# A change to a kernel

A Trainium2 kernel in raw Bass. Each change is traced through the code before it is run; then its result is given, and at the end why.

## The kernel

This version passes the check below. Parts that the changes do not touch are left out, as marked.

~~~python
from contextlib import ExitStack
import concourse.bass as bass
from concourse import mybir
F32 = mybir.dt.float32
BF16 = mybir.dt.bfloat16
U32 = mybir.dt.uint32
I32 = mybir.dt.int32
ALU = mybir.AluOpType
ACT = mybir.ActivationFunctionType
AX = mybir.AxisListType.X
P = 128
B, SEQ, D = 8, 256, 256
TILES = B * SEQ // P
KC = D // P
# ... lines 15 to 18 left out
MEM, SH, SD_ = 64, 4, 64
SVW = SD_ + 1
HID = 1024
E_ROUTED, E_ALL, EH = 8, 10, 128
FF = 512
SLOTS, E_SLOT_HID = 1024, 1024
# ... lines 25 to 59 left out
STAGES = list(PACKS)
# ... lines 61 to 72 left out
    at, out = 0, {}
# ... lines 74 to 93 left out
class Signals:
    def __init__(self, pool, stage, trips, lanes, **per):
        self.stage, self.trips, self.lanes, self.per = stage, trips, lanes, per
        at = {n: pool.called(stage, n) for n in per}
        self.sems = {n: pool.lanes(at[n], lanes) for n in per}
        self.base = {n: list(pool.raised[at[n]]) for n in per}
        for n, k in per.items():
            for lane in range(lanes):
                pool.raised[at[n]][lane] += trips * k
        self.ends = [pool.raised["done"][lane] for lane in (0, 1)]
    def up(self, name, lane=0):
        return self.sems[name][lane], 1
    def at(self, name, lane, trip, n):
        k = self.per[name]
        assert n <= k, (self.stage, name, n, k)
        return self.sems[name][lane], trip * k + (self.base[name][lane] + n)
class Chain:
    def __init__(self, eng, sig, lane, trip):
        self.eng, self.sig, self.lane, self.trip, self.n = eng, sig, lane, trip, 0
    def link(self, ins):
        self.n += 1
        ins.then_inc(*self.sig.up("dve_step", self.lane))
        self.eng.wait_ge(*self.sig.at("dve_step", self.lane, self.trip, self.n))
    def close(self):
        assert self.n == self.sig.per["dve_step"], (self.sig.stage, self.n)
# ... lines 119 to 123 left out
        self.tensor, self.size, self.at = tensor, size, 0
    def take(self, *shape, dt=None):
        n = 1
        for s in shape:
            n *= s
        words = n if dt is None else (n + 1) // 2
        ap = self.tensor[:, self.at:self.at + words]
        self.at += words
        assert self.at <= self.size, (self.at, self.size)
        if dt is not None:
            ap = ap.bitcast(dt)
        if len(shape) == 2:
            ap = ap.rearrange("p (a b) -> p a b", a=shape[0])
        if len(shape) == 3:
            ap = ap.rearrange("p (a b c) -> p a b c", a=shape[0], b=shape[1])
        return ap
def enter(k, eng, sig):
    for lane in (0, 1):
        if sig.base["done"][lane]:
            eng.wait_ge(sig.sems["done"][lane], sig.base["done"][lane])
    sem, value = k.loaded[sig.stage]
    if value:
        eng.wait_ge(sem, value)
def hold(k, eng, name):
    eng.sem_inc(k.held[name], 1)
def x_of(k, trip, lane, lanes=2):
    return k.x[:, bass.ts(trip * lanes + lane, 2), :]
# ... lines 151 to 154 left out
def w_of(k, stage, name, rows=None):
    at, n = k.pack[stage][name]
    ap = k.slot[stage][:, at:at + n]
    return ap if rows is None else ap.rearrange("p (r n) -> p r n", r=rows)
def row_of(k, stage, name):
    at, n = k.rows[stage][name]
    return k.slot[stage][0:1, at:at + n]
def spread_of(k, stage, name):
    at, n = k.spread[stage][name]
    return k.slot[stage][:, at:at + n]
def col_of(k, name, c=0, parts=P):
    at, _ = k.colpos[name]
    return k.cols[0:parts, at + c:at + c + 1]
# ... lines 168 to 171 left out
    at, n = k.maskpos[name]
# ... lines 173 to 185 left out
        ins = v.bn_stats(st[:, 6 * t:6 * t + 6], src[:, t, :])
# ... lines 187 to 189 left out
        ins = v.bn_aggr(st[:, 12 + 2 * t:14 + 2 * t], st[:, 6 * t:6 * t + 6])
# ... lines 191 to 194 left out
        ins = v.tensor_scalar(dst[:, t, :], src[:, t, :], st[:, 12 + 2 * t:13 + 2 * t], st[:, 18 + t:19 + t],
                              ALU.subtract, ALU.mult)
# ... lines 197 to 208 left out
    ch = Chain(dve, s.rest, 0, 0)
    for t in range(TILES):
        ins = v.bn_aggr(k.norm[:, t, :], k.stats[:, 6 * t:6 * t + 6])
# ... lines 212 to 215 left out
def ln_apply(k, trip, lane, lanes, dst):
    x, tiles = x_of(k, trip, lane, lanes), bass.ts(trip * lanes + lane, 2)
    norm, rstd = k.norm[:, tiles, :], k.rstd[:, tiles]
    for t in (0, 1):
        ins = k.nc.vector.tensor_scalar(dst[:, t, :], x[:, t, :], norm[:, t, 0:1], rstd[:, t:t + 1], ALU.subtract,
                                        ALU.mult)
    return ins
# ... lines 223 to 226 left out
def transpose_z_tensor(k, pe, sig, lane, trip, src, out):
    for c in range(KC):
        for t in (0, 1):
            ins = k.nc.tensor.transpose(out[:, (2 * c + t) * P:(2 * c + t + 1) * P], src[:, t, c * P:(c + 1) * P],
                                        k.ident[:, :])
    return ins
def products(k, out, pairs, row=None, start=True):
    n = len(pairs) + (row is not None)
    for i, (lhsT, rhs) in enumerate(pairs):
        ins = k.nc.tensor.matmul(out, lhsT, rhs, start=start and i == 0, stop=i == n - 1)
    if row is not None:
        ins = k.nc.tensor.matmul(out, k.ones[0:1, 0:out.shape[0]], row, start=False, stop=True)
    return ins
def proj_feature(k, out, w, src, cols, n):
    return products(k, out, [(w[:, c, cols:cols + n], src[:, c, :]) for c in range(KC)])
def proj_token(k, out, src, t, w, row=None, kc=KC):
# ... lines 243 to 255 left out
    buf.qT = c.take(HC, SEQ)
    buf.kT = c.take(HC, SEQ if a.causal else CTX)
    buf.v = c.take(nkb, H * a.vw)
    buf.s = c.take(4, 512)
    buf.probT = c.take(4, 512)
    buf.raw = c.take(HC, P)
    buf.o = c.take(2, H * a.width)
    buf.oT = c.take(H * a.width // P, SEQ)
    buf.m, buf.rec, buf.sums = c.take(H), c.take(H), c.take(H)
    if a.topk:
        buf.left = c.take(4, 512)
        buf.top = c.take(H, 4 * 8)
# ... lines 268 to 291 left out
    s_ps, s_sb, at = half_views(k, lane, a, buf, r, lo)
# ... lines 293 to 311 left out
    s_ps, s_sb, at = half_views(k, lane, a, buf, r, lo)
# ... lines 313 to 321 left out
    k.nc.scalar.activation(s_sb, s_sb, ACT.Exp, scale=a.scale).then_inc(*sig.up(a.p + "prob", lane))
# ... lines 323 to 369 left out
    at, n = chunks[0], len(chunks)
# ... lines 371 to 376 left out
        ins = k.nc.tensor.transpose(bank(k, lane, 1)[:, c * P:(c + 1) * P], buf.raw[:, c, :], k.ident[:, :])
# ... lines 378 to 381 left out
    at, n = 4 * chunks[0], 4 * len(chunks)
    e = a.width
    rec = buf.rec[:, 0:n]
# ... lines 385 to 396 left out
    for lane, r, before, other, turned in attention_units(a):
        buf = bufs[lane]
# ... lines 399 to 411 left out
    for lane, r, before, other, turned in attention_units(a):
# ... lines 413 to 421 left out
    for lane, r, before, other, turned in attention_units(a):
        ch, buf = chains[lane], bufs[lane]
# ... lines 424 to 449 left out
def out_tensor(k, pe, sig, lane, trip, a, buf, w, row, kc=KC):
    pe.wait_ge(*sig.at(a.p + "oT", lane, trip, 1))
    for t in (0, 1):
        ins = proj_token(k, bank(k, lane, 0)[:, t * D:(t + 1) * D], buf.oT, t * P, w, row, kc)
    ins.then_inc(*sig.up("out_ps", lane))
def residual_vector(k, dve, sig, lane, trip, i=0):
# ... lines 456 to 461 left out
    transpose_z_tensor(k, pe, sig, lane, trip, buf.z, bank(k, lane, 0)).then_inc(*sig.up("zT_ps", lane))
# ... lines 463 to 472 left out
def cross_qkv_tensor(k, pe, sig, lane, trip, a, buf, stage, n=""):
# ... lines 474 to 485 left out
        ins = k.nc.scalar.activation(buf.qT[:, c, :], bank(k, lane, c // 2)[:, c % 2 * SEQ:(c % 2 + 1) * SEQ],
                                     ACT.Identity, bias=col_of(k, bq, c))
# ... lines 488 to 504 left out
    for buf in bufs:
        buf.ctxT = c.take(KC, CTX)
# ... lines 507 to 509 left out
    sig = Signals(k.signals, stage, B // 2, 2, z=1, zT_ps=1, zT=1, ctx=1, qkv_ps=1, q=1, kv=1, oT_ps=1, oT=1,
                  out_ps=1, done=1, dve_step=k.steps[stage], **attention_signals(a), **more)
# ... lines 512 to 515 left out
        for lane, buf in enumerate(s.bufs):
            zT_tensor(k, pe, s.sig, lane, trip, buf)
        for lane, buf in enumerate(s.bufs):
# ... lines 519 to 522 left out
        for lane, buf in enumerate(s.bufs):
            oT_tensor(k, pe, s.sig, lane, trip, s.a, buf)
        for lane, buf in enumerate(s.bufs):
# ... lines 526 to 529 left out
        for lane, buf in enumerate(s.bufs):
            zT_scalar(k, act, s.sig, lane, trip, buf)
        for lane, buf in enumerate(s.bufs):
            q_scalar(k, act, s.sig, lane, trip, s.a, buf, s.stage + "_bq")
        attention_scalar(k, act, s.sig, trip, s.a, s.bufs)
        for lane, buf in enumerate(s.bufs):
# ... lines 536 to 541 left out
        for lane, buf in enumerate(s.bufs):
            ln_vector(k, dve, s.sig, lane, trip, buf)
        for lane, buf in enumerate(s.bufs):
            cross_kv_vector(k, dve, s.sig, lane, trip, s.a, buf, s.stage + "_bk")
        attention_vector(k, dve, s.sig, trip, chains, s.a, s.bufs)
        for lane, buf in enumerate(s.bufs):
            residual_vector(k, dve, s.sig, lane, trip)
        for ch in chains:
# ... lines 550 to 553 left out
        for lane, buf in enumerate(s.bufs):
# ... lines 555 to 557 left out
    buf = Bag(
        zT_all=c.take(KC, B * SEQ + MEM), z_all=c.take((TILES + 1) * D), swa_all=c.take((TILES + 1) * D),
        kT_mem=c.take(KC, MEM), v_mem=c.take(SH * SVW), dw1=c.take(KC, HID), dw2=c.take(HID // P, D),
        db1=c.take(HID // P), db2=c.take(D), keep=c.take(1))
    start = c.at
    buf.z, buf.zT, buf.st = c.take(2, D), c.take(KC, SEQ), c.take(22)
    buf.qT, buf.kT, buf.v = c.take(KC, SEQ), c.take(KC, SEQ), c.take(2, SH * SVW)
    buf.s, buf.probT, buf.o, buf.oT, buf.m = c.take(4, SEQ), c.take(2, 512), c.take(D), c.take(KC, P), c.take(8)
    c.at = start
    grad = Bag(zT=c.take(KC, P), z=c.take(D), sg=c.take(HID), a=c.take(HID), g=c.take(HID),
                           aT=c.take(HID // P, P), e=c.take(D), eT=c.take(KC, P))
    c.at = start
    mem = Bag(zT=c.take(KC, SEQ), swa=c.take(2, D), swaT=c.take(KC, SEQ), aT=c.take(HID // P, SEQ),
                          om=c.take(2, D), omT=c.take(KC, SEQ), g1=c.take(2, D), g2=c.take(2, D))
    buf.grad, buf.mem = grad, mem
# ... lines 573 to 577 left out
    first = dict(window)
    for name in ("s_ps", "s_sb", "prob", "probT_ps", "probT_a", "o_ps", "o", "oT_ps", "oT", "out_ps", "swa"):
        first[name] = 1
    for name in ("z", "z_kept", "zT_ps", "zT"):
        del first[name]
    sig = lambda trips, **per: Signals(k.signals, "L0_attn", trips, 1, **per)
    norms = norms_plan(k, "L0_attn")
    return Bag(
        buf=buf, norms=norms, first=Signals(k.signals, "L0_attn", 1, 2, done=1),
        window_mem=sig(1, dve_step=n["window_mem"], **first), window=sig(B, dve_step=n["window"], **window),
        grad_mem=sig(1, dve_step=n["grad_mem"], **gradient), grad=sig(TILES, dve_step=n["grad"], **gradient),
        update=sig(1, dve_step=n["update"], done=1),
# ... lines 590 to 607 left out
def window_tensor(k, pe, sig, buf, trip, mem=False):
    mm, tr = k.nc.tensor.matmul, k.nc.tensor.transpose
# ... lines 610 to 612 left out
        zT = buf.zT_all[:, :, B * SEQ:B * SEQ + MEM]
# ... lines 614 to 1164 left out
def L1_attn_scalar(k, act, s):
    sig = s.sig
    enter(k, act, sig)
    with act.Fori(0, sig.trips) as trip:
# ... lines 1169 to 1177 left out
        for lane, buf in enumerate(s.bufs):
            act.wait_ge(*sig.at("f_ps", lane, trip, 1))
            for c in range(FF // P):
                ins = k.nc.scalar.activation(buf.f[:, c, :],
                                             bank(k, lane, c // 2)[:, c % 2 * SEQ:(c % 2 + 1) * SEQ], ACT.Relu,
                                             bias=col_of(k, "L1_attn_ff1b", c))
# ... lines 1184 to 1214 left out
def two_attentions_plan(k):
    a, b = attention("self"), attention("cross", p="c_")
    c, bufs = lane_buffers(k)
    for buf in bufs:
        attention_buffers(c, a, buf)
        buf.second = Bag(zT=buf.zT, ctxT=c.take(KC, CTX), qT=buf.qT, kT=buf.kT, v=buf.v, s=buf.s,
                                     probT=buf.probT, raw=buf.raw, o=buf.o, oT=buf.oT, m=buf.m,
                         rec=buf.rec, sums=buf.sums)
        buf.ctxT = buf.second.ctxT
    norms = norms_plan(k, "L1_xattn")
    sig = Signals(k.signals, "L1_xattn", B // 2, 2, z=1, zT_ps=1, zT=1, ctx=1, qkv_ps=1, q=1, v_ps=1, kv=1, oT_ps=1,
                  oT=1, hT_ps=1, zT2=1, c_qkv_ps=1, c_q=1, c_kv=1, c_oT_ps=1, c_oT=1, out_ps=1, done=1,
                  dve_step=k.steps["L1_xattn"], **attention_signals(a), **attention_signals(b))
# ... lines 1228 to 1330 left out
def fp8_plan(k):
# ... lines 1332 to 1336 left out
    w = Bag(q=c.take(KC, D, dt=BF16), u=c.take(KC * D), power=c.take(KC * D), near=c.take(KC * D),
                        scale=c.take(1), **{n: c.take(2) for n in ("r", "rh", "rl", "sh", "sl", "e", "part", "r1", "r2")})
    norms = norms_plan(k, "L1_ffn")
    prep = Signals(k.signals, "L1_ffn", 1, 1, dve_step=k.steps["fp8_prep"], done=1)
    sig = Signals(k.signals, "L1_ffn", B // 2, 2, z=1, zT_ps=1, zT=1, q=1, out_ps=1, done=1,
                  dve_step=k.steps["L1_ffn"])
    return Bag(norms=norms, bufs=bufs, w=w, prep=prep, sig=sig)
def L1_ffn_tensor(k, pe, s):
    sig = s.sig
    enter(k, pe, sig)
    with pe.Fori(0, sig.trips) as trip:
        for lane, buf in enumerate(s.bufs):
            zT_tensor(k, pe, sig, lane, trip, buf)
        for lane, buf in enumerate(s.bufs):
# ... lines 1351 to 1353 left out
            ins.then_inc(*sig.up("out_ps", lane))
def L1_ffn_scalar(k, act, s):
    enter(k, act, s.sig)
    with act.Fori(0, s.sig.trips) as trip:
        for lane, buf in enumerate(s.bufs):
            act.wait_ge(*s.sig.at("zT_ps", lane, trip, 1))
            k.nc.scalar.activation(buf.zb.rearrange("p c t -> p (c t)"), bank(k, lane, 0), ACT.Copy)\
                .then_inc(*s.sig.up("zT", lane))
def L1_ffn_vector(k, dve, s):
# ... lines 1363 to 1370 left out
    v.tensor_tensor(w.scale, scalar_of(k, "s_in"), scalar_of(k, "s_k"), ALU.mult).then_inc(*s.prep.up("done"))
    ch.close()
    enter(k, dve, sig)
    with dve.Fori(0, sig.trips) as trip:
# ... lines 1375 to 1383 left out
        for lane, buf in enumerate(s.bufs):
            ch = chains[lane]
            x = x_of(k, trip, lane)
            dve.wait_ge(*sig.at("out_ps", lane, trip, 1))
# ... lines 1388 to 1430 left out
def group_tensor(k, pe, s, lane, trip, buf, g):
    mm, r = k.nc.tensor.matmul, g // 4
# ... lines 1433 to 1447 left out
def group_out_tensor(k, pe, s, lane, trip, buf, g):
    mm, prob = k.nc.tensor.matmul, s.prob[:, g % 2]
# ... lines 1450 to 1462 left out
def L2_attn_tensor(k, pe, s):
# ... lines 1464 to 1466 left out
    with pe.Fori(0, sig.trips) as trip:
        for lane, buf in enumerate(s.bufs):
# ... lines 1469 to 1471 left out
            transpose_z_tensor(k, pe, sig, lane, trip, buf.z, k.ps[:, 3 * lane, :]).then_inc(*sig.up("zT_ps", lane))
        for lane, buf in enumerate(s.bufs):
            pe.wait_ge(*sig.at("zT", lane, trip, 1))
            for i in (0, 1):
                proj_feature(k, k.ps[0:NH1, 3 * lane, i * SEQ:(i + 1) * SEQ], wqkv, buf.zT, i * NH1, NH1)
# ... lines 1477 to 1489 left out
        for lane, buf in enumerate(s.bufs):
# ... lines 1491 to 1493 left out
            for t in (0, 1):
                ins = products(k, k.ps[:, lane, t * D:(t + 1) * D],
                               [(buf.oT[0:NH1, 0, t * P:(t + 1) * P], w_of(k, st, "wout")[0:NH1, :])])
            ins.then_inc(*sig.up("out_ps", lane))
def L2_attn_scalar(k, act, s):
    sig, a = s.sig, k.nc.scalar.activation
    enter(k, act, sig)
    with act.Fori(0, sig.trips) as trip:
        for lane, buf in enumerate(s.bufs):
            act.wait_ge(*sig.at("zT_ps", lane, trip, 1))
            a(buf.zT.rearrange("p c t -> p (c t)"), k.ps[:, 3 * lane, :], ACT.Copy).then_inc(*sig.up("zT", lane))
        for lane, buf in enumerate(s.bufs):
            for g in range(GROUPS):
# ... lines 1507 to 1509 left out
                elif lane == 1:
                    act.wait_ge(*sig.at("pv_ps", 0, trip, GROUPS - 1 + g))
                a(s.prob[:, g % 2], k.ps[:, 3 * (g % 2):3 * (g % 2) + 3, :], ACT.Exp, scale=NH1 ** -0.5)\
# ... lines 1513 to 1520 left out
def L2_attn_vector(k, dve, s):
# ... lines 1522 to 1528 left out
    with dve.Fori(0, sig.trips) as trip:
        chains = [Chain(dve, sig, lane, trip) for lane in (0, 1)]
# ... lines 1531 to 1547 left out
            for pair in range(GROUPS // 2):
                dve.wait_ge(*sig.at("pv_ps", lane, trip, 2 * pair + 2))
                if pair == 0:
                    dve.wait_ge(*s.moved.at("rows", lane, trip, ROWS_DMAS * 16))
                v.tensor_copy(buf.raw[:, 2 * pair:2 * pair + 2, :].rearrange("p g t -> p (g t)"),
                              k.ps[:, 6 + pair % 2, :]).then_inc(*sig.up("raw", lane))
        for lane, buf in enumerate(s.bufs):
            ch = chains[lane]
            out, sums, rec = (buf.oT[0:NH1, i, :] for i in range(3))
            dve.wait_ge(*s.moved.at("heads", lane, trip, 2 * 4 * 16))
            ch.link(v.reciprocal(rec, sums))
            v.tensor_tensor(out, out, rec, ALU.mult).then_inc(*sig.up("oT", lane))
        for lane, buf in enumerate(s.bufs):
            ch = chains[lane]
            x = x_of(k, trip, lane)
            dve.wait_ge(*sig.at("out_ps", lane, trip, 1))
            v.tensor_tensor(x, x, k.ps[:, lane, :].rearrange("p (t d) -> p t d", t=2), ALU.add)\
                .then_inc(*sig.up("done", lane))
            ch.close()
SC = SLOTS // P
SH_HALF = SLOTS // 2
def slots_plan(k):
    c, bufs = lane_buffers(k, 1)
    buf = bufs[0]
# ... lines 1572 to 1585 stand in the diff
    ch.link(v.tensor_tensor(squares, src, src, ALU.mult))
    ch.link(v.tensor_reduce(st[:, 0:n], squares, AX, ALU.add))
    rsqrt(k, ch.link, st[:, n:2 * n], st[:, 0:n], st[:, 2 * n:3 * n])
    ch.link(v.tensor_scalar(st[:, n:2 * n], st[:, n:2 * n], 1e12, None, ALU.min))
# ... lines 1590 to 1597 stand in the diff
        for c in range(KC):
# ... lines 1599 to 1699 stand in the diff
    enter(k, dve, s.prep)
    norms_vector(k, dve, s.norms)
    rms_vector(k, ch, buf.slots, buf.slots, buf.out, buf.norm, SC).then_inc(*s.prep.up("se"))
    dve.wait_ge(*s.prep.at("seT", 0, 0, 1))
# ... lines 1704 to 1744 stand in the diff
        buf.zn = c.take(2, D)
        buf.a, buf.b, buf.c = c.take(KC, SEQ), c.take(KC, SEQ), c.take(KC, SEQ)
        buf.prod, buf.sum = c.take(KC, SEQ), c.take(KC, SEQ)
    ones = c.take(SEQ)
    norms = norms_plan(k, "L3_attn")
    prep = Signals(k.signals, "L3_attn", 1, 1, done=1)
    sig = Signals(k.signals, "L3_attn", B // 2, 2, z=1, zT_ps=1, zT=1, abc_ps=1, abc=1, o=1, out_ps=1, done=1,
                  dve_step=k.steps["L3_attn"])
    return Bag(norms=norms, bufs=bufs, ones=ones, prep=prep, sig=sig)
def L3_attn_tensor(k, pe, s):
    sig = s.sig
    enter(k, pe, sig)
    with pe.Fori(0, sig.trips) as trip:
        for lane, buf in enumerate(s.bufs):
            pe.wait_ge(*sig.at("z", lane, trip, 1))
            transpose_z_tensor(k, pe, sig, lane, trip, buf.zn, bank(k, lane, 3)).then_inc(*sig.up("zT_ps", lane))
        for lane, buf in enumerate(s.bufs):
            pe.wait_ge(*sig.at("zT", lane, trip, 1))
            for i, w in enumerate(("wa", "wb", "wc")):
                for c in range(KC):
                    ins = proj_feature(k, bank(k, lane, i)[:, c * SEQ:(c + 1) * SEQ], w_of(k, "L3_attn", w, KC),
                                       buf.zT, c * P, P)
            ins.then_inc(*sig.up("abc_ps", lane))
        for lane, buf in enumerate(s.bufs):
            pe.wait_ge(*sig.at("o", lane, trip, 1))
            for t in (0, 1):
                for c in range(KC):
                    ins = k.nc.tensor.transpose(bank(k, lane, 3)[:, (2 * t + c) * P:(2 * t + c + 1) * P],
                                                buf.b[:, c, t * P:(t + 1) * P], k.ident[:, :])
            ins.then_inc(*sig.up("out_ps", lane))
def L3_attn_scalar(k, act, s):
    sig, a = s.sig, k.nc.scalar.activation
    enter(k, act, sig)
    with act.Fori(0, sig.trips) as trip:
        for lane, buf in enumerate(s.bufs):
            act.wait_ge(*sig.at("zT_ps", lane, trip, 1))
            for c in range(KC):
                ins = a(buf.zT[:, c, :], bank(k, lane, 3)[:, c * SEQ:(c + 1) * SEQ], ACT.Identity,
                        bias=col_of(k, "L3_attn_be", c), scale=col_of(k, "L3_attn_g", c))
            ins.then_inc(*sig.up("zT", lane))
        for lane, buf in enumerate(s.bufs):
            act.wait_ge(*sig.at("abc_ps", lane, trip, 1))
            for i, (dst, fn, b) in enumerate(((buf.a, ACT.Sigmoid, "ba"), (buf.b, ACT.Identity, "bb"),
                                              (buf.c, ACT.Identity, "bc"))):
                for c in range(KC):
                    ins = a(dst[:, c, :], bank(k, lane, i)[:, c * SEQ:(c + 1) * SEQ], fn,
                            bias=col_of(k, "L3_attn_" + b, c))
            ins.then_inc(*sig.up("abc", lane))
def L3_attn_vector(k, dve, s):
# ... lines 1794 to 1798 left out
    with dve.Fori(0, sig.trips) as trip:
        chains = [Chain(dve, sig, lane, trip) for lane in (0, 1)]
        for lane, buf in enumerate(s.bufs):
            ch = chains[lane]
            dve.wait_ge(*sig.at("done", lane, trip, 0))
            hold(k, dve, "vector")
            ch.link(ln_apply(k, trip, lane, 2, buf.z))
            layernorm(k, ch, buf.z, buf.zn, buf.st).then_inc(*sig.up("z", lane))
        for lane, buf in enumerate(s.bufs):
            ch = chains[lane]
            flat = lambda ap: ap.rearrange("p c t -> p (c t)")
# ... lines 1810 to 1813 left out
            ch.link(v.tensor_scalar(flat(buf.a), flat(buf.prod), 1e-8, None, ALU.add))
            ch.link(v.reciprocal(flat(buf.a), flat(buf.a)))
            ch.link(v.tensor_tensor(flat(buf.a), flat(buf.b), flat(buf.a), ALU.mult))
# ... lines 1817 to 1819 left out
            for c in range(KC):
                ins = v.scalar_tensor_tensor(buf.b[:, c, :], buf.sum[:, c, :], col_of(k, "L3_attn_h0", c),
                                             buf.prod[:, c, :], ALU.add, ALU.mult)
            ch.link(ins)
            v.tensor_tensor(flat(buf.b), flat(buf.b), flat(buf.c), ALU.mult).then_inc(*sig.up("o", lane))
        for lane, buf in enumerate(s.bufs):
            ch = chains[lane]
            x = x_of(k, trip, lane)
            dve.wait_ge(*sig.at("out_ps", lane, trip, 1))
            ch.link(v.tensor_tensor(buf.z, buf.z, bank(k, lane, 3).rearrange("p (t d) -> p t d", t=2), ALU.add))
            v.tensor_tensor(x, x, buf.z, ALU.add).then_inc(*sig.up("done", lane))
            ch.close()
FW = 2 * HD
def features_plan(k):
    a = attention("cross", hd=FW, width=FW, scale=1.0 / 16.0)
# ... lines 1835 to 1839 left out
    sig = Signals(k.signals, "L3_xattn", B // 2, 2, z=1, zT_ps=1, zT=1, ctx=1, qkv_ps=1, q=1, kv=1, oT_ps=1, oT=1,
                  out_ps=1, done=1, dve_step=k.steps["L3_xattn"], **attention_signals(a))
# ... lines 1842 to 1868 left out
def L3_xattn_scalar(k, act, s):
    sig, a = s.sig, k.nc.scalar.activation
    enter(k, act, sig)
    with act.Fori(0, sig.trips) as trip:
        for lane, buf in enumerate(s.bufs):
            zT_scalar(k, act, sig, lane, trip, buf)
        for lane, buf in enumerate(s.bufs):
            act.wait_ge(*sig.at("qkv_ps", lane, trip, 1))
            a(buf.qT.rearrange("p c t -> p (c t)"), banks(k, lane, 0, 2).rearrange("p b f -> p (b f)"), ACT.Exp,
              scale=col_of(k, "sign"))
            a(buf.kT, bank(k, lane, 2).rearrange("p (c f) -> p c f", c=HC)[:, :, 0:CTX], ACT.Exp,
              scale=col_of(k, "sign"))
# ... lines 1881 to 1883 left out
            a(v[:, :, HD:2 * HD], v_ps, ACT.Exp, scale=-1.0).then_inc(*sig.up("q", lane))
# ... lines 1885 to 1899 left out
CYCLES = 3
GN = 4
def coupling_plan(k):
# ... lines 1903 to 1911 left out
    sig = Signals(k.signals, "L3_ffn", B // 2, 2, z=1, g_ps=GN, gT=GN, oT_ps=CYCLES, oT=CYCLES,
                  hid_ps=3 * CYCLES, hid=3 * CYCLES, tf_ps=CYCLES, tf=CYCLES, turn=CYCLES, done=1, stored=16,
                  dve_step=k.steps["L3_ffn"])
    return Bag(norms=norms, bufs=bufs, w=w, prep=prep, sig=sig)
def L3_ffn_tensor(k, pe, s):
    sig, mm, st = s.sig, k.nc.tensor.matmul, "L3_ffn"
# ... lines 1918 to 1920 left out
    with pe.Fori(0, sig.trips) as trip:
# ... lines 1922 to 1932 left out
        for lane, buf in enumerate(s.bufs):
            pe.wait_ge(*sig.at("gT", lane, trip, 2))
            products(k, bank(k, lane, 3)[0:64, 8:9], [(gc2, buf.g1)]).then_inc(*sig.up("g_ps", lane))
# ... lines 1936 to 1939 left out
        for i in range(CYCLES):
# ... lines 1941 to 1945 left out
            for lane, buf in enumerate(s.bufs):
# ... lines 1947 to 1949 left out
                ins.then_inc(*sig.up("hid_ps", lane))
            for lane, buf in enumerate(s.bufs):
                pe.wait_ge(*sig.at("hid", lane, trip, 3 * i + 1))
                proj_feature(k, bank(k, lane, 2)[:, 0:SEQ], cn2, buf.h1, 0, P).then_inc(*sig.up("hid_ps", lane))
            for lane, buf in enumerate(s.bufs):
                pe.wait_ge(*sig.at("hid", lane, trip, 3 * i + 2))
                products(k, bank(k, lane, 0)[0:64, 0:SEQ], [(cn3, buf.h2)]).then_inc(*sig.up("hid_ps", lane))
            for lane, buf in enumerate(s.bufs):
                pe.wait_ge(*sig.at("hid", lane, trip, 3 * i + 3))
# ... lines 1959 to 1963 left out
def L3_ffn_scalar(k, act, s):
    sig, a = s.sig, k.nc.scalar.activation
    enter(k, act, sig)
    with act.Fori(0, sig.trips) as trip:
        for lane, buf in enumerate(s.bufs):
            act.wait_ge(*sig.at("g_ps", lane, trip, 1))
            a(buf.gT, bank(k, lane, 3)[:, 0:KC], ACT.Copy).then_inc(*sig.up("gT", lane))
        for lane, buf in enumerate(s.bufs):
            act.wait_ge(*sig.at("g_ps", lane, trip, 2))
            a(buf.g1, bank(k, lane, 3)[:, 4:5], ACT.Gelu, bias=col_of(k, "L3_ffn_gb1")).then_inc(*sig.up("gT", lane))
        for lane, buf in enumerate(s.bufs):
            act.wait_ge(*sig.at("g_ps", lane, trip, 3))
            a(buf.g2b[0:64, :], bank(k, lane, 3)[0:64, 8:9].broadcast_to([64, P]), ACT.Gelu,
              bias=col_of(k, "L3_ffn_gb2", 0, 64)).then_inc(*sig.up("gT", lane))
# ... lines 1978 to 1981 left out
        for i in range(CYCLES):
            for lane, buf in enumerate(s.bufs):
                act.wait_ge(*sig.at("oT_ps", lane, trip, i + 1))
                a(buf.zT.rearrange("p c t -> p (c t)"), bank(k, lane, 0), ACT.Copy).then_inc(*sig.up("oT", lane))
            for lane, buf in enumerate(s.bufs):
                act.wait_ge(*sig.at("hid_ps", lane, trip, 3 * i + 1))
                for c in range(KC):
                    ins = a(buf.h1[:, c, :], bank(k, lane, 1)[:, c * SEQ:(c + 1) * SEQ], ACT.Gelu,
                            bias=col_of(k, "L3_ffn_cb1", c))
                ins.then_inc(*sig.up("hid", lane))
            for lane, buf in enumerate(s.bufs):
                act.wait_ge(*sig.at("hid_ps", lane, trip, 3 * i + 2))
                a(buf.h2, bank(k, lane, 2)[:, 0:SEQ], ACT.Gelu, bias=col_of(k, "L3_ffn_cb2"))\
                    .then_inc(*sig.up("hid", lane))
# ... lines 1996 to 2050 left out
def build(nc, a):
    ctx = ExitStack()
    with ctx:
        sb = lambda name, shape, dt=F32: ctx.enter_context(nc.sbuf_tensor(name, shape, dt))
# ... lines 2055 to 2064 left out
        slots = [sb(f"weights_{i}", [P, slot_size[i]]) for i in (0, 1)]
# ... lines 2066 to 2111 left out
        last = {st: (s[st].memory if st == "L0_attn" else s[st].sig) for st in STAGES}
# ... lines 2113 to 2118 left out
        def _(sp):
# ... lines 2120 to 2139 left out
            for tile, name in constants:
                dst = tile[:, :, :] if name == "ctxT" else tile[:, :]
                src = a[name].rearrange("(c p) t -> p c t", p=P) if name == "ctxT" else a[name][:, :]
# ... lines 2143 to 2337 left out
~~~

## The check

Each version is built for the chip and then run in the instruction-level simulator with its race detector on. The run must end, and the outputs must be finite and agree with the reference within bounds. A version can fail by a data race, a semaphore race, a deadlock, NaN or inf, wrong values, a read of memory that it has not written, or a refusal by the build. The simulator fills memory that was never written with NaN and refuses most reads of bytes that still belong to an earlier tile. The race detector takes semaphore waits and drains, with what follows from them, as order. Queue order serves between TensorE's matmuls and transposes, except in the row-tile case below; on another engine it does not order a compute instruction's write after an earlier compute instruction's read, whatever the distance. It also counts as data races, when nothing orders them, two engines on one PSUM bank and 32-partition quadrant, reads included; two matmuls from different row tiles of one tiling mode into one bank and quadrant; and two Pool instructions in which different Q7 cores both read or both write the same 16 partitions, the cores being counted from each operand's start partition. A wait on an engine's compute instruction covers its earlier compute instructions. Most reads of SBUF or PSUM bytes last written under another tensor's name are refused, padding included.

## Change 1, to the kernel above

~~~diff
--- before.py
+++ after.py
@@ -1572,14 +1572,16 @@
     buf.seT, buf.norm, buf.slots = c.take(KC, SLOTS), c.take(3 * SC), w_of(k, "L2_ffn", "slots", SC)
     buf.ex = c.take(SC, SEQ)
     buf.disp = c.take(2, SLOTS)
+    buf.l = c.take(2 * SLOTS)
+    buf.combT = c.take(SC, SEQ)
     buf.slotsT, buf.hT, buf.out = c.take(KC, SLOTS), c.take(E_SLOT_HID // P, SH_HALF), c.take(SC, D)
-    buf.m = c.take(4 * SC)
-    buf.zn = c.take(2, D)
+    buf.m, buf.rec = c.take(2 * SC + 4), c.take(2)
+    buf.zn, buf.sq = c.take(2, D), c.take(2, D)
     norms = norms_plan(k, "L2_ffn")
     prep = Signals(k.signals, "L2_ffn", 1, 1, se=1, seT_ps=1, seT=1, done=1, dve_step=k.steps["slots_prep"])
-    sig = Signals(k.signals, "L2_ffn", B, 1, z=1, zT_ps=1, zT=1, lT_ps=1, lmax=1, ex=1, disp=1, dispT_ps=1, dispT_a=1,
-                  dispT_v=1, slots_ps=1, slots=1, hid_ps=16, hid=16, proc_ps=2, proc=2, l_ps=1, cmax=1, comb=1,
-                  combT_ps=1, combT_a=1, combT_v=1, out_ps=1, done=1, dve_step=k.steps["L2_ffn"])
+    sig = Signals(k.signals, "L2_ffn", B, 1, z=1, zT_ps=1, zT=1, lT_ps=1, lmax=1, ex=1, l=1, l_ps=1, cmax=1, comb=1,
+                  disp=1, dispT_ps=1, dispT_a=1, dispT_v=1, slots_ps=1, slots=1, combT_ps=1, combT_a=1, combT_v=1,
+                  hid_ps=16, hid=16, proc_ps=2, proc=2, out_ps=1, done=1, dve_step=k.steps["L2_ffn"])
     return Bag(norms=norms, buf=buf, prep=prep, sig=sig)
 def rms_vector(k, ch, src, dst, squares, st, n):
     v = k.nc.vector
@@ -1590,8 +1592,111 @@
     for i in range(n):
         ins = v.tensor_scalar(dst[:, i, :], src[:, i, :], st[:, n + i:n + i + 1], float(D) ** 0.5, ALU.mult, ALU.mult)
     return ins
+def hidden_tensor(k, pe, s, e, half, first, last):
+    w1 = w_of(k, "L2_ffn", "w1", KC)
+    for j in range(first, last):
+        n = 8 * half + j
+        if n >= 2:
+            pe.wait_ge(*s.sig.at("hid", 0, e, n - 1))
+        elif n == 0:
+            pe.wait_ge(*s.sig.at("slots", 0, e, 1))
+        proj_feature(k, k.ps[:, 4 + j % 2, :], w1, s.buf.slotsT[:, :, half * 512:(half + 1) * 512], j * P, P)\
+            .then_inc(*s.sig.up("hid_ps"))
+def processed_tensor(k, pe, s, e, half, first, last):
+    w2 = w_of(k, "L2_ffn", "w2", E_SLOT_HID // P)
+    if first == 0:
+        pe.wait_ge(*s.sig.at("hid", 0, e, 8 * half + 8))
+        if half:
+            pe.wait_ge(*s.sig.at("proc", 0, e, 1))
+        else:
+            pe.wait_ge(*s.sig.at("done", 0, e, 0))
+    for n in range(first, last):
+        ins = products(k, k.ps[:, 6 + n // 2, n % 2 * D:(n % 2 + 1) * D],
+                       [(s.buf.hT[:, j, n * P:(n + 1) * P], w2[:, j, :]) for j in range(E_SLOT_HID // P)])
+    if last == 4:
+        ins.then_inc(*s.sig.up("proc_ps"))
+def combined_tensor(k, pe, s, e):
+    for name, n in (("proc", 2), ("combT_a", 1), ("combT_v", 1)):
+        pe.wait_ge(*s.sig.at(name, 0, e, n))
+    for t in (0, 1):
+        ins = products(k, k.ps[:, 6, t * D:(t + 1) * D],
+                       [(s.buf.combT[:, n, t * P:(t + 1) * P], s.buf.out[:, n, :]) for n in range(SC)])
+    ins.then_inc(*s.sig.up("out_ps"))
+def slot_zT_tensor(k, pe, s, f, first):
+    pe.wait_ge(*s.sig.at("z", 0, f, 1))
+    if not first:
+        pe.wait_ge(*s.sig.at("combT_a", 0, f, 0))
+        pe.wait_ge(*s.sig.at("combT_v", 0, f, 0))
+    transpose_z_tensor(k, pe, s.sig, 0, f, s.buf.zn, k.ps[:, 0, :]).then_inc(*s.sig.up("zT_ps"))
+def logits_tensor(k, pe, s, f):
+    pe.wait_ge(*s.sig.at("zT", 0, f, 1))
+    for n in range(SC):
+        ins = proj_feature(k, k.ps[:, n // 2, n % 2 * SEQ:(n % 2 + 1) * SEQ], s.buf.seT, s.buf.zT, n * P, P)
+    ins.then_inc(*s.sig.up("lT_ps"))
+def to_token_tensor(k, src, t):
+    for n in range(SC):
+        ins = k.nc.tensor.transpose(k.ps[:, 2 * t + n // 4, n % 4 * P:(n % 4 + 1) * P], src[:, n, t * P:(t + 1) * P],
+                                    k.ident[:, :])
+    return ins
+def logits_turn_tensor(k, pe, s, f):
+    pe.wait_ge(*s.sig.at("l", 0, f, 1))
+    pe.wait_ge(*s.sig.at("ex", 0, f, 1))
+    for t in (0, 1):
+        ins = to_token_tensor(k, s.buf.l.rearrange("p (n t) -> p n t", n=SC), t)
+    ins.then_inc(*s.sig.up("l_ps"))
+def dispatch_turn_tensor(k, pe, s, f):
+    pe.wait_ge(*s.sig.at("disp", 0, f, 1))
+    pe.wait_ge(*s.sig.at("comb", 0, f, 1))
+    for t in (0, 1):
+        ins = to_token_tensor(k, s.buf.ex, t)
+    ins.then_inc(*s.sig.up("dispT_ps"))
+def slots_tensor(k, pe, s, f):
+    pe.wait_ge(*s.sig.at("dispT_a", 0, f, 1))
+    pe.wait_ge(*s.sig.at("dispT_v", 0, f, 1))
+    for c in range(KC):
+        for half in (0, 1):
+            ins = products(k, k.ps[:, 2 * c + half, :],
+                           [(s.buf.zn[:, t, c * P:(c + 1) * P], s.buf.disp[:, t, half * 512:(half + 1) * 512])
+                            for t in (0, 1)])
+    ins.then_inc(*s.sig.up("slots_ps"))
+def combine_turn_tensor(k, pe, s, f):
+    pe.wait_ge(*s.sig.at("slots", 0, f, 1))
+    comb = s.buf.l.rearrange("p (t n) -> p t n", t=2)
+    for n in range(SC):
+        for t in (0, 1):
+            ins = k.nc.tensor.transpose(k.ps[:, n // 2, (n % 2 * 2 + t) * P:(n % 2 * 2 + t + 1) * P],
+                                        comb[:, t, n * P:(n + 1) * P], k.ident[:, :])
+    ins.then_inc(*s.sig.up("combT_ps"))
+def slots_step_tensor(k, pe, s, e, f, first=False):
+    if e is not None:
+        hidden_tensor(k, pe, s, e, 0, 0, 4)
+    if f is not None:
+        slot_zT_tensor(k, pe, s, f, first)
+    if e is not None:
+        hidden_tensor(k, pe, s, e, 0, 4, 8)
+    if f is not None:
+        logits_tensor(k, pe, s, f)
+    if e is not None:
+        processed_tensor(k, pe, s, e, 0, 0, 3)
+    if f is not None:
+        logits_turn_tensor(k, pe, s, f)
+    if e is not None:
+        processed_tensor(k, pe, s, e, 0, 3, 4)
+        hidden_tensor(k, pe, s, e, 1, 0, 4)
+    if f is not None:
+        dispatch_turn_tensor(k, pe, s, f)
+    if e is not None:
+        hidden_tensor(k, pe, s, e, 1, 4, 8)
+    if f is not None:
+        slots_tensor(k, pe, s, f)
+    if e is not None:
+        processed_tensor(k, pe, s, e, 1, 0, 4)
+    if f is not None:
+        combine_turn_tensor(k, pe, s, f)
+    if e is not None:
+        combined_tensor(k, pe, s, e)
 def L2_ffn_tensor(k, pe, s):
-    sig, buf, tr, mm = s.sig, s.buf, k.nc.tensor.transpose, k.nc.tensor.matmul
+    buf, tr = s.buf, k.nc.tensor.transpose
     enter(k, pe, s.prep)
     pe.wait_ge(*s.prep.at("se", 0, 0, 1))
     for n in range(SC):
@@ -1599,101 +1704,116 @@
             ins = tr(k.ps[:, 2 * c + n // 4, n % 4 * P:(n % 4 + 1) * P], buf.slots[:, n, c * P:(c + 1) * P],
                      k.ident[:, :])
     ins.then_inc(*s.prep.up("seT_ps"))
-    enter(k, pe, sig)
-    w1, w2 = w_of(k, "L2_ffn", "w1", KC), w_of(k, "L2_ffn", "w2", E_SLOT_HID // P)
-    with pe.Fori(0, sig.trips) as trip:
-        pe.wait_ge(*sig.at("z", 0, trip, 1))
-        transpose_z_tensor(k, pe, sig, 0, trip, buf.zn, k.ps[:, 0, :]).then_inc(*sig.up("zT_ps"))
-        pe.wait_ge(*sig.at("zT", 0, trip, 1))
+    enter(k, pe, s.sig)
+    slots_step_tensor(k, pe, s, None, 0, first=True)
+    with pe.Fori(0, B - 1) as trip:
+        slots_step_tensor(k, pe, s, trip, trip + 1)
+    slots_step_tensor(k, pe, s, B - 1, None)
+def gelu_scalar(k, act, s, e, half, first, last):
+    for j in range(first, last):
+        act.wait_ge(*s.sig.at("hid_ps", 0, e, 8 * half + j + 1))
+        if half and j == 0:
+            act.wait_ge(*s.sig.at("proc_ps", 0, e, 1))
+        k.nc.scalar.activation(s.buf.hT[:, j, :], k.ps[:, 4 + j % 2, :], ACT.Gelu).then_inc(*s.sig.up("hid"))
+def slots_step_scalar(k, act, s, e, f):
+    sig, buf, a = s.sig, s.buf, k.nc.scalar.activation
+    flat = lambda ap: ap.rearrange("p b f -> p (b f)")
+    if e is not None:
+        gelu_scalar(k, act, s, e, 0, 0, 4)
+    if f is not None:
+        act.wait_ge(*sig.at("zT_ps", 0, f, 1))
+        for c in range(KC):
+            ins = a(buf.zT[:, c, :], k.ps[:, 0, c * SEQ:(c + 1) * SEQ], ACT.Copy, scale=col_of(k, "L2_ffn_gx", c))
+        ins.then_inc(*sig.up("zT"))
+    if e is not None:
+        gelu_scalar(k, act, s, e, 0, 4, 8)
+    if f is not None:
+        act.wait_ge(*sig.at("lmax", 0, f, 1))
         for n in range(SC):
-            ins = proj_feature(k, k.ps[:, 4 + n // 2, n % 2 * SEQ:(n % 2 + 1) * SEQ], buf.seT, buf.zT, n * P, P)
-        ins.then_inc(*sig.up("lT_ps"))
+            ins = a(buf.ex[:, n, :], k.ps[:, n // 2, n % 2 * SEQ:(n % 2 + 1) * SEQ], ACT.Exp,
+                    bias=buf.m[:, n:n + 1], accum_out=buf.m[:, SC + n:SC + n + 1])
+        ins.then_inc(*sig.up("ex"))
+        act.wait_ge(*sig.at("cmax", 0, f, 1))
+        comb = buf.l.rearrange("p (t n) -> p t n", t=2)
         for t in (0, 1):
-            for half in (0, 1):
-                ins = products(k, k.ps[:, 2 * t + half, :],
-                               [(buf.zT[:, c, t * P:(t + 1) * P], buf.seT[:, c, half * 512:(half + 1) * 512])
-                                for c in range(KC)])
-        ins.then_inc(*sig.up("l_ps"))
-        pe.wait_ge(*sig.at("disp", 0, trip, 1))
-        for t in (0, 1):
-            for n in range(SC):
-                ins = tr(k.ps[:, 4 + 2 * t + n // 4, n % 4 * P:(n % 4 + 1) * P], buf.ex[:, n, t * P:(t + 1) * P],
-                         k.ident[:, :])
-        ins.then_inc(*sig.up("dispT_ps"))
-        pe.wait_ge(*sig.at("dispT_a", 0, trip, 1))
-        pe.wait_ge(*sig.at("dispT_v", 0, trip, 1))
+            ins = a(comb[:, t, :], flat(k.ps[:, 2 * t:2 * t + 2, :]), ACT.Exp,
+                    bias=buf.m[:, 2 * SC + t:2 * SC + t + 1], accum_out=buf.m[:, 2 * SC + 2 + t:2 * SC + 3 + t])
+        ins.then_inc(*sig.up("comb"))
+    if e is not None:
+        gelu_scalar(k, act, s, e, 1, 0, 4)
+    if f is not None:
+        act.wait_ge(*sig.at("dispT_ps", 0, f, 1))
+        a(buf.disp[:, 0, :], flat(k.ps[:, 0:2, :]), ACT.Copy).then_inc(*sig.up("dispT_a"))
+    if e is not None:
+        gelu_scalar(k, act, s, e, 1, 4, 8)
+    if f is not None:
+        act.wait_ge(*sig.at("slots_ps", 0, f, 1))
         for c in range(KC):
-            for half in (0, 1):
-                ins = products(k, k.ps[:, 4 + 2 * c + half, :],
-                               [(buf.zn[:, t, c * P:(c + 1) * P], buf.disp[:, t, half * 512:(half + 1) * 512])
-                                for t in (0, 1)])
-        ins.then_inc(*sig.up("slots_ps"))
-        pe.wait_ge(*sig.at("slots", 0, trip, 1))
-        for half in (0, 1):
-            for j in range(E_SLOT_HID // P):
-                n = 8 * half + j
-                if n >= 4:
-                    pe.wait_ge(*sig.at("hid", 0, trip, n - 3))
-                proj_feature(k, k.ps[:, 4 + j % 4, :], w1, buf.slotsT[:, :, half * 512:(half + 1) * 512], j * P, P)\
-                    .then_inc(*sig.up("hid_ps"))
-            pe.wait_ge(*sig.at("hid", 0, trip, 8 * half + 8))
-            for n in range(4):
-                ins = products(k, k.ps[:, 4 + n // 2, n % 2 * D:(n % 2 + 1) * D],
-                               [(buf.hT[:, j, n * P:(n + 1) * P], w2[:, j, :]) for j in range(E_SLOT_HID // P)])
-            ins.then_inc(*sig.up("proc_ps"))
-            pe.wait_ge(*sig.at("proc", 0, trip, half + 1))
-        pe.wait_ge(*sig.at("comb", 0, trip, 1))
-        for n in range(SC):
-            for t in (0, 1):
-                ins = tr(k.ps[:, 4 + n // 2, (n % 2 * 2 + t) * P:(n % 2 * 2 + t + 1) * P],
-                         buf.disp[:, t, n * P:(n + 1) * P], k.ident[:, :])
-        ins.then_inc(*sig.up("combT_ps"))
-        pe.wait_ge(*sig.at("combT_a", 0, trip, 1))
-        pe.wait_ge(*sig.at("combT_v", 0, trip, 1))
-        for t in (0, 1):
-            ins = products(k, k.ps[:, 0, t * D:(t + 1) * D],
-                           [(buf.ex[:, n, t * P:(t + 1) * P], buf.out[:, n, :]) for n in range(SC)])
-        ins.then_inc(*sig.up("out_ps"))
+            ins = a(buf.slotsT[:, c, :], flat(k.ps[:, 2 * c:2 * c + 2, :]), ACT.Copy, scale=col_of(k, "L2_ffn_gx", c))
+        ins.then_inc(*sig.up("slots"))
+        act.wait_ge(*sig.at("combT_ps", 0, f, 1))
+        if e is not None:
+            act.wait_ge(*sig.at("out_ps", 0, e, 1))
+        a(flat(buf.combT[:, 0:SC // 2, :]), flat(k.ps[:, 0:2, :]), ACT.Copy).then_inc(*sig.up("combT_a"))
 def L2_ffn_scalar(k, act, s):
-    sig, buf, a = s.sig, s.buf, k.nc.scalar.activation
+    a = k.nc.scalar.activation
     enter(k, act, s.prep)
     act.wait_ge(*s.prep.at("seT_ps", 0, 0, 1))
     for c in range(KC):
-        ins = a(buf.seT[:, c, :], k.ps[:, 2 * c:2 * c + 2, :].rearrange("p b f -> p (b f)"), ACT.Copy,
+        ins = a(s.buf.seT[:, c, :], k.ps[:, 2 * c:2 * c + 2, :].rearrange("p b f -> p (b f)"), ACT.Copy,
                 scale=col_of(k, "L2_ffn_gs", c))
     ins.then_inc(*s.prep.up("seT"))
-    enter(k, act, sig)
-    with act.Fori(0, sig.trips) as trip:
-        act.wait_ge(*sig.at("zT_ps", 0, trip, 1))
-        for c in range(KC):
-            ins = a(buf.zT[:, c, :], k.ps[:, 0, c * SEQ:(c + 1) * SEQ], ACT.Copy, scale=col_of(k, "L2_ffn_gx", c))
-        ins.then_inc(*sig.up("zT"))
-        act.wait_ge(*sig.at("lmax", 0, trip, 1))
-        for n in range(SC):
-            ins = a(buf.ex[:, n, :], k.ps[:, 4 + n // 2, n % 2 * SEQ:(n % 2 + 1) * SEQ], ACT.Exp,
-                    bias=buf.m[:, n:n + 1], accum_out=buf.m[:, SC + n:SC + n + 1])
-        ins.then_inc(*sig.up("ex"))
-        act.wait_ge(*sig.at("dispT_ps", 0, trip, 1))
-        a(buf.disp[:, 0, :], k.ps[:, 4:6, :].rearrange("p b f -> p (b f)"), ACT.Copy).then_inc(*sig.up("dispT_a"))
-        act.wait_ge(*sig.at("slots_ps", 0, trip, 1))
-        for c in range(KC):
-            ins = a(buf.slotsT[:, c, :], k.ps[:, 4 + 2 * c:6 + 2 * c, :].rearrange("p b f -> p (b f)"), ACT.Copy,
-                    scale=col_of(k, "L2_ffn_gx", c))
-        ins.then_inc(*sig.up("slots"))
-        for half in (0, 1):
-            if half:
-                act.wait_ge(*sig.at("proc_ps", 0, trip, 1))
-            for j in range(E_SLOT_HID // P):
-                act.wait_ge(*sig.at("hid_ps", 0, trip, 8 * half + j + 1))
-                a(buf.hT[:, j, :], k.ps[:, 4 + j % 4, :], ACT.Gelu).then_inc(*sig.up("hid"))
-        act.wait_ge(*sig.at("cmax", 0, trip, 1))
+    enter(k, act, s.sig)
+    slots_step_scalar(k, act, s, None, 0)
+    with act.Fori(0, B - 1) as trip:
+        slots_step_scalar(k, act, s, trip, trip + 1)
+    slots_step_scalar(k, act, s, B - 1, None)
+def processed_vector(k, dve, s, e, half):
+    dve.wait_ge(*s.sig.at("proc_ps", 0, e, half + 1))
+    k.nc.vector.tensor_copy(s.buf.out[:, 4 * half:4 * half + 4, :].rearrange("p n d -> p (n d)"),
+                            k.ps[:, 6:8, :].rearrange("p b f -> p (b f)")).then_inc(*s.sig.up("proc"))
+def slots_step_vector(k, dve, s, e, f, first=False):
+    sig, buf, v = s.sig, s.buf, k.nc.vector
+    flat = lambda ap: ap.rearrange("p b f -> p (b f)")
+    if f is not None:
+        ch = Chain(dve, sig, 0, f)
+        if not first:
+            dve.wait_ge(*sig.at("slots_ps", 0, f, 0))
+        hold(k, dve, "vector")
+        ch.link(ln_apply(k, f, 0, 1, buf.z))
+        rms_vector(k, ch, buf.z, buf.zn, buf.sq, buf.norm, 2).then_inc(*sig.up("z"))
+        dve.wait_ge(*sig.at("lT_ps", 0, f, 1))
+        v.tensor_reduce(buf.m[:, 0:SC], k.ps[:, 0:4, :].rearrange("p b (c t) -> p (b c) t", c=2), AX, ALU.max,
+                        negate=True).then_inc(*sig.up("lmax"))
+        v.tensor_copy(buf.l, flat(k.ps[:, 0:4, :])).then_inc(*sig.up("l"))
+        dve.wait_ge(*sig.at("ex", 0, f, 1))
+        ch.link(v.reciprocal(buf.m[:, SC:2 * SC], buf.m[:, SC:2 * SC]))
+        v.tensor_tensor(buf.ex, buf.ex, buf.m[:, SC:2 * SC].unsqueeze(2).broadcast_to([P, SC, SEQ]), ALU.mult)\
+            .then_inc(*sig.up("disp"))
+        dve.wait_ge(*sig.at("l_ps", 0, f, 1))
+        v.tensor_reduce(buf.m[:, 2 * SC:2 * SC + 2], k.ps[:, 0:4, :].rearrange("p (t h) f -> p t (h f)", t=2), AX,
+                        ALU.max, negate=True).then_inc(*sig.up("cmax"))
+    if e is not None:
+        processed_vector(k, dve, s, e, 0)
+    if f is not None:
+        dve.wait_ge(*sig.at("dispT_ps", 0, f, 1))
+        v.tensor_copy(buf.disp[:, 1, :], flat(k.ps[:, 2:4, :])).then_inc(*sig.up("dispT_v"))
+    if e is not None:
+        processed_vector(k, dve, s, e, 1)
+        dve.wait_ge(*sig.at("out_ps", 0, e, 1))
+        hold(k, dve, "vector")
+        x = x_of(k, e, 0, 1)
         for t in (0, 1):
-            ins = a(buf.disp[:, t, :], k.ps[:, 2 * t:2 * t + 2, :].rearrange("p b f -> p (b f)"), ACT.Exp,
-                    bias=buf.m[:, 2 * SC + t:2 * SC + t + 1], accum_out=buf.m[:, 2 * SC + 2 + t:2 * SC + 3 + t])
-        ins.then_inc(*sig.up("comb"))
-        act.wait_ge(*sig.at("combT_ps", 0, trip, 1))
-        a(buf.ex[:, 0:SC // 2, :].rearrange("p n t -> p (n t)"), k.ps[:, 4:6, :].rearrange("p b f -> p (b f)"), ACT.Copy)\
-            .then_inc(*sig.up("combT_a"))
+            ins = v.scalar_tensor_tensor(x[:, t, :], k.ps[:, 6, t * D:(t + 1) * D], buf.rec[:, t:t + 1], x[:, t, :],
+                                         ALU.mult, ALU.add)
+        ins.then_inc(*sig.up("done"))
+    if f is not None:
+        dve.wait_ge(*sig.at("combT_ps", 0, f, 1))
+        if e is not None:
+            dve.wait_ge(*sig.at("done", 0, e, 1))
+        v.tensor_copy(flat(buf.combT[:, SC // 2:SC, :]), flat(k.ps[:, 2:4, :])).then_inc(*sig.up("combT_v"))
+        ch.link(v.reciprocal(buf.rec, buf.m[:, 2 * SC + 2:2 * SC + 4]))
+        ch.close()
 def L2_ffn_vector(k, dve, s):
     sig, buf, v = s.sig, s.buf, k.nc.vector
     ch = Chain(dve, s.prep, 0, 0)
@@ -1704,41 +1824,10 @@
     v.memset(buf.m, 0.0).then_inc(*s.prep.up("done"))
     ch.close()
     enter(k, dve, sig)
-    with dve.Fori(0, sig.trips) as trip:
-        ch = Chain(dve, sig, 0, trip)
-        dve.wait_ge(*sig.at("done", 0, trip, 0))
-        hold(k, dve, "vector")
-        ch.link(ln_apply(k, trip, 0, 1, buf.z))
-        rms_vector(k, ch, buf.z, buf.zn, buf.out[:, 0:2, :], buf.norm, 2).then_inc(*sig.up("z"))
-        dve.wait_ge(*sig.at("lT_ps", 0, trip, 1))
-        v.tensor_reduce(buf.m[:, 0:SC], k.ps[:, 4:8, :].rearrange("p b (c t) -> p (b c) t", c=2), AX, ALU.max,
-                        negate=True).then_inc(*sig.up("lmax"))
-        dve.wait_ge(*sig.at("l_ps", 0, trip, 1))
-        v.tensor_reduce(buf.m[:, 2 * SC:2 * SC + 2], k.ps[:, 0:4, :].rearrange("p (t h) f -> p t (h f)", t=2), AX,
-                        ALU.max, negate=True).then_inc(*sig.up("cmax"))
-        dve.wait_ge(*sig.at("ex", 0, trip, 1))
-        ch.link(v.reciprocal(buf.m[:, SC:2 * SC], buf.m[:, SC:2 * SC]))
-        for n in range(SC):
-            ins = v.tensor_scalar(buf.ex[:, n, :], buf.ex[:, n, :], buf.m[:, SC + n:SC + n + 1], None, ALU.mult)
-        ins.then_inc(*sig.up("disp"))
-        dve.wait_ge(*sig.at("dispT_ps", 0, trip, 1))
-        v.tensor_copy(buf.disp[:, 1, :], k.ps[:, 6:8, :].rearrange("p b f -> p (b f)")).then_inc(*sig.up("dispT_v"))
-        for half in (0, 1):
-            dve.wait_ge(*sig.at("proc_ps", 0, trip, half + 1))
-            v.tensor_copy(buf.out[:, 4 * half:4 * half + 4, :].rearrange("p n d -> p (n d)"),
-                          k.ps[:, 4:6, :].rearrange("p b f -> p (b f)")).then_inc(*sig.up("proc"))
-        dve.wait_ge(*sig.at("combT_ps", 0, trip, 1))
-        v.tensor_copy(buf.ex[:, SC // 2:SC, :].rearrange("p n t -> p (n t)"),
-                      k.ps[:, 6:8, :].rearrange("p b f -> p (b f)")).then_inc(*sig.up("combT_v"))
-        ch.link(v.reciprocal(buf.m[:, 2 * SC + 2:2 * SC + 4], buf.m[:, 2 * SC + 2:2 * SC + 4]))
-        dve.wait_ge(*sig.at("out_ps", 0, trip, 1))
-        hold(k, dve, "vector")
-        x = x_of(k, trip, 0, 1)
-        for t in (0, 1):
-            ins = v.scalar_tensor_tensor(x[:, t, :], k.ps[:, 0, t * D:(t + 1) * D],
-                                         buf.m[:, 2 * SC + 2 + t:2 * SC + 3 + t], x[:, t, :], ALU.mult, ALU.add)
-        ins.then_inc(*sig.up("done"))
-        ch.close()
+    slots_step_vector(k, dve, s, None, 0, first=True)
+    with dve.Fori(0, B - 1) as trip:
+        slots_step_vector(k, dve, s, trip, trip + 1)
+    slots_step_vector(k, dve, s, B - 1, None)
 def scan_plan(k):
     c, bufs = lane_buffers(k)
     for buf in bufs:
~~~

### Trace

1. Hunks, in order.
- `slots_plan`: adds `buf.l` (2048 words), `buf.combT` (2048), `buf.rec` (2), `buf.sq` (512); `buf.m` shrinks from 32 to 20 words; new signal `l=1`.
- New TensorE helpers: hidden in banks 4 and 5, processed in banks 6 and 7, combined in bank 6, everything for sequence `f` in banks 0 to 3. Token logits come from transposing `buf.l`.
- `L2_ffn_tensor`, `L2_ffn_scalar`: prologue `(None, 0)`, loop `(trip, trip + 1)`, epilogue `(7, None)`.
- ScalarE: `comb` is written into `buf.l`; `combT` first half.
- VectorE: new copy of banks 0 to 3 into `buf.l`, broadcast multiply, `buf.rec`, same three-part loop.

2. Counts. For e = 0..7 and f = 0..7 each signal is raised its `per` count per sequence, in ascending order. `dve_step` links per f: one for `ln_apply`, those of `rms_vector`, two reciprocals, as before, so `ch.close()` meets `k.steps["L2_ffn"]`. `hold` runs 16 times, as before. `at(name, 0, f, 0)` means "sequence f-1 finished". Highest index of `buf.m` is 2·8+3+1 = 20, which fits. SBUF grows by 4598 words, about 18 KiB a partition; the arena size line is left out, so no total can be formed.

3. Banks 0 to 3 after the logits, prologue, f = 0. TensorE raises `lT_ps`. VectorE then issues:
`v.tensor_reduce(buf.m[:, 0:SC], k.ps[:, 0:4, :]...).then_inc(*sig.up("lmax"))`
`v.tensor_copy(buf.l, flat(k.ps[:, 0:4, :])).then_inc(*sig.up("l"))`
ScalarE issues:
`act.wait_ge(*sig.at("lmax", 0, f, 1))`
then eight `a(buf.ex[:, n, :], k.ps[:, n // 2, ...], ACT.Exp, ...)`, n = 0, 1 reading bank 0, up to n = 6, 7 reading bank 3, on all 128 partitions.
Is the copy ordered against those Exp reads? `lmax` is attached to the reduce, which stands before the copy, so the wait covers the reduce and earlier instructions only. ScalarE's previous wait in the prologue is `zT_ps` for f = 0; it never waits on `l`. In the other direction, VectorE's `dve.wait_ge(*sig.at("ex", 0, f, 1))` comes after the copy. The only waiter on `l` is TensorE in `logits_turn_tensor`, which waits on `l` and `ex` both and orders only what follows. So a VectorE read of banks 0 to 3 and ScalarE reads of the same banks, in all four quadrants, have no order between them. The Trainium skill, "PSUM — Partial Sum Buffer", states that two engines on one bank and quadrant collide, a ScalarE read with a VectorE read included, and that colliding readers mostly get wrong data. The check counts this as a data race. Both accesses are released by the end of the same reduce, in every f, with f = 0 first. In the earlier version VectorE's next PSUM read after `lmax` was banks 0 to 3 while Exp read banks 4 to 7.

4. Before that point, f = 0. `slot_zT_tensor` writes bank 0 after `z`; ScalarE's `seT` copies read banks 0 to 3 in prep. VectorE waits `seT` before the memset raising prep `done`, and `z` follows it: ordered. `logits_tensor` overwrites bank 0 after `zT`, which covers ScalarE's reads of it. The reduce writes `buf.m[:, 0:8]` after the memset; `enter(k, dve, sig)` waits `done` at the base that includes prep's increment. `buf.sq` is written by the first link of `rms_vector` before it is reduced. Nothing printed fails earlier than step 3.

5. Later uses of banks 0 to 3. `logits_turn_tensor` waits `l` and `ex`, covering both readers. ScalarE's `comb` Exp waits `cmax`, raised by VectorE's reduce on the same banks; VectorE's next PSUM read there waits `dispT_ps`, which follows `comb`. `comb` overwrites `buf.l` after `cmax`, which follows `l_ps`, so the transposes have read it. `dispT_a` reads banks 0 and 1, `dispT_v` banks 2 and 3: disjoint. `slots_tensor` waits both. `combine_turn_tensor` waits `slots`. The next `slot_zT_tensor` waits `combT_a` and `combT_v` of f-1, which also orders the next write of `buf.l` after the `combT_ps` transposes.

6. Banks 4 and 5. n = 2 writes bank 4 after `hid` ≥ 1, the gelu of n = 0; n = 8 (bank 4) waits `hid` 7, the gelu of n = 6. For n = 0 of e ≥ 1, `processed_tensor` half 1 of e-1 waited `hid` 16. Gelu half 1 overwrites `hT` after `proc_ps` 1. Gelu half 0 of e waits `hid_ps`, raised by a matmul issued after processed half 1 of e-1, and a wait on TensorE covers its earlier instructions.

7. `slotsT` for f is written after `slots_ps` f, issued behind hidden half 1 of e, its last reader. Hidden half 0 of e = f waits `slots`.

8. Banks 6 and 7, `buf.out`. Processed half 0 waits `done` of e-1, the residual that reads bank 6; half 1 waits `proc` 1; combined waits `proc` 2. Each group opens with `start=True` and finishes before the next in its bank. `buf.out` rewriting follows `proc_ps` of e+1, behind combined e. `combT` for f: ScalarE waits `out_ps` e; VectorE waited `out_ps` e and `done` e. `buf.rec` is rewritten after `done` e, and read after the link.

9. `buf.m[:, 18:20]`: the reciprocal reads it after `combT_ps`, which follows `comb`; the link completes before `ln_apply` of the next f. `buf.ex`: Exp f follows `lmax` f, `lT_ps` f, behind the dispatch transposes of f-1. `buf.zn` waits `slots_ps` of f-1.

10. Deadlock, trip 0 (e = 0, f = 1). TensorE `logits_turn` needs `ex`; ScalarE has finished gelu 0..7 and needs only `lmax`. ScalarE waits `cmax`, needing `l_ps`, issued before hidden half 1. `dispatch_turn` needs `comb` and follows hidden 8..11, where n = 10 waits `hid` 9: gelu 8 comes after `comb`, waits `proc_ps` 1, already issued. `combine_turn` waits `slots`, raised before ScalarE's `out_ps` wait. Combined waits `combT` of e, from the previous step. VectorE's `proc` 2 precedes its `out_ps` wait. No cycle forms; the epilogue e = 7 is a subset.

11. Build. The copy spans four contiguous banks, 2048 fp32, as the old reduce over `k.ps[:, 4:8, :]` spanned four. The broadcast multiply has both SBUF inputs starting at partition 0, a zero step on a free dimension only. `scalar_tensor_tensor` takes one PSUM tensor input. Transposes read SBUF.

12. Weighing. A refusal for space cannot be judged from printed lines. The unordered pair of step 3 exists on every schedule and is reached in the prologue at f = 0, ahead of any output comparison. The forecast is a data race: VectorE's copy into `buf.l` against ScalarE's Exp on PSUM banks 0 to 3.

Verdict before the run: it fails with a data race (chance of passing: 4 in 100).

### Result

The version failed with a data race.

~~~text
PsumBankConflict: PSUM bank conflict (core 0): Activation READ(ps) and the earlier DVE READ(ps) both use PSUM bank 0, partitions 0-31, and nothing orders them: the earlier instruction is DVE instruction #4968 and engine Activation is only synchronized with DVE instructions through #4967.
Prior Instruction I-11079 : DVE TensorCopy out=[dt.float32@arena_set+7214:[[27000, 128], [1, 2048]]] in=[dt.float32@ps_set:[[4096, 128], [1, 2048]]]  update:S[of_stage_6_0]++1
Current Instruction I-6238 : ACT Activation wait:S[of_stage_4_0]>=98 out=[dt.float32@arena_set+3118:[[27000, 128], [1, 256]], dt.float32@arena_set+19510:[[27000, 128], [1, 1]]] in=[dt.float32@ps_set:[[4096, 128], [1, 256]], dt.float32@arena_set+19502:[[27000, 128], [1, 1]], 1, 0] func=ActivationFunctionType.Exp 
  Fil
~~~

## Trying a fix

Step 3 found this. The prior DVE TensorCopy raises `of_stage_6_0`, the `l` signal; the Activation waits only on `of_stage_4_0` >= 98, the `lmax` signal. Hence #4968 stays uncovered beyond #4967, with both reading bank 0. The cut message names no other pair. ScalarE must also wait for `l`.

~~~diff
--- before.py
+++ after.py
@@ -1730,4 +1730,5 @@
     if f is not None:
         act.wait_ge(*sig.at("lmax", 0, f, 1))
+        act.wait_ge(*sig.at("l", 0, f, 1))
         for n in range(SC):
             ins = a(buf.ex[:, n, :], k.ps[:, n // 2, n % 2 * SEQ:(n % 2 + 1) * SEQ], ACT.Exp,
~~~

The added wait puts all eight Exp reads behind the copy of banks 0 to 3, in the prologue and every loop trip. VectorE issues that copy straight after the reduce and before its wait on `ex`, so no cycle forms. No count or space total changes, and the next `l` increment follows the next `lT_ps`. The later uses of the banks, `buf.l` and `buf.m` appear ordered; the risk is a fault hidden in omitted lines. Chance of passing: 90 in 100.

The patched version passed the check.

The run confirms that ScalarE's missing wait on `l` was the fault, and no second one showed; the patched version was not run on a chip. The patch cures it and adds no order beyond what the shared banks need. Exp can no longer start while the copy runs. The token logits still come from transposing `buf.l`. The kept `lmax` wait is now redundant, since `l` follows it on VectorE.

## Why change 1 failed

The Trainium skill, "PSUM — Partial Sum Buffer", gives the rule: two engines on one bank and quadrant at the same time collide, reads included. A wait on an engine's compute instruction covers it and that engine's earlier compute instructions, but none behind it.

The earlier kernel also ran Exp after `lmax`, on banks 4 to 7. There VectorE's next access to those banks waited on `dispT_ps`, which follows `disp` and so `ex`.

A chip would likely be harmed, since nothing held the two reads apart, and that page reports status 1004 and wrong data for colliding readers (not run).

The trace in hindsight. Step 3 decided it, and the run of the patched version bears it out. Step 2 is false in "Highest index of `buf.m` is 2·8+3+1 = 20": 20 is the slice end and the highest index is 19, inside the 20 words. The space doubt of steps 2 and 12 is settled: the build accepted the kernel, and by the message's offsets the buffers end at 19502 + 20 + 2 + 512 + 512 = 20548 in rows of 27000. Step 2's match with `k.steps` and step 4's `done` base rested on left-out lines. The message does not name f; f = 0 is likely. The trace named no second fault, and the patched version showed none.

To carry over. When a change adds an access to PSUM banks behind the instruction whose signal releases another engine onto the same banks, check which instruction carries that signal: the wait covers nothing issued after it, and two engines that nothing orders on one bank and quadrant can collide, even if both only read.
